# A change to a kernel

A Trainium2 kernel in Tile for eight cores. Each change is traced through the code before it is run; then its result is given, and at the end why.

## The inputs

From the reference program:

~~~python
kernel_name = 'mk_xattn_seq_d1_seqx_r2_2a8985'
def setup_float32(seed: int=0):
    np.random.seed(seed)
    _w = jnp.asarray
    def _rec_inputs():
        import jax
        import jax.numpy as jnp
        _rk = jax.random.key(0)
        x = -0.000125 + 0.9999 * jax.random.normal(jax.random.fold_in(_rk, 1), (8, 1024, 1024), jnp.float32)
        _lenS = 1024 - jax.random.randint(jax.random.fold_in(_rk, 7), (8,), 0, max(1, 1024 // 4) + 1, jnp.int32)
        _lenS2 = 64 - jax.random.randint(jax.random.fold_in(_rk, 8), (8,), 0, max(1, 64 // 4) + 1, jnp.int32)
        _ctx_1024P = jax.random.normal(jax.random.fold_in(_rk, 11), (8, 16, 512), jnp.float32)
        _ctx_1024c = jax.random.dirichlet(jax.random.fold_in(_rk, 511), 0.3 * jnp.ones((16,), jnp.float32), (8, 64))
        _ctx_1024t = jnp.einsum('bsk,bkd->bsd', _ctx_1024c, _ctx_1024P)
        _ctx_1024t = _ctx_1024t * jax.lax.rsqrt(jnp.mean(jnp.square(_ctx_1024t)) + 1e-12) * 0.953939
        ctx_1024 = 4.13588e-05 + 0.999923 * (_ctx_1024t + 0.3 * jax.random.normal(jax.random.fold_in(_rk, 611), (8, 64, 512), jnp.float32))
        return (x, ctx_1024)
    x, ctx_1024 = _rec_inputs()
    def _L0_xattn_setup():
        import jax, jax.numpy as jnp
        import numpy as np
        EPS = 1e-06
        def _rmsnorm(x, w):
            var = jnp.mean(jnp.square(x), axis=-1, keepdims=True)
            return x * jax.lax.rsqrt(var + EPS) * w
        key = jax.random.key(0)
        ks = jax.random.split(key, 6)
        B, N, M = (4, 2048, 1024)
        d_model, memory_dim = (1024, 512)
        hidden_states = jax.random.normal(ks[0], (B, N, d_model), dtype=jnp.float32)
        memory = jax.random.normal(ks[1], (B, M, memory_dim), dtype=jnp.float32)
        W_mem = jax.random.normal(ks[2], (d_model, memory_dim), dtype=jnp.float32) / np.sqrt(memory_dim)
        W_gate = jax.random.normal(ks[3], (d_model, 2 * d_model), dtype=jnp.float32) / np.sqrt(2 * d_model)
        b_gate = jax.random.normal(ks[4], (d_model,), dtype=jnp.float32) * 0.01
        norm_w = jnp.ones((d_model,), dtype=jnp.float32)
        return {'hidden_states': hidden_states, 'memory': memory, 'W_mem': W_mem, 'W_gate': W_gate, 'b_gate': b_gate, 'norm_w': norm_w}
    _L0_xattn_all = _L0_xattn_setup()
    _L0_xattn_in = {k: v for k, v in _L0_xattn_all.items() if k in ('W_mem', 'W_gate', 'b_gate', 'norm_w')}
    del _L0_xattn_all
    return {'x': x, 'ctx_1024': ctx_1024, 'L0_xattn_W_mem': _L0_xattn_in['W_mem'], 'L0_xattn_W_gate': _L0_xattn_in['W_gate'], 'L0_xattn_b_gate': _L0_xattn_in['b_gate'], 'L0_xattn_norm_w': _L0_xattn_in['norm_w']}
def setup_inputs():
    return {k: jnp.asarray(v).astype(jnp.bfloat16) for k, v in setup_float32(0).items()}
~~~

## The kernel

This version passes the check below.

~~~python
import concourse.bass as bass
from concourse import masks, mybir
from concourse.libnrt import get_dma_mask_from_physical, logical_to_physical_core_id
ALL = ("core_a", "core_b", "hbm")
BF = mybir.dt.bfloat16
F32 = mybir.dt.float32
I32 = mybir.dt.int32
ET = mybir.EngineType
AF = mybir.ActivationFunctionType
ALU = mybir.AluOpType
AX = mybir.AxisListType
EPS = 1e-6
CUT = 512
ORDER = (1, 2, 4, 5, 6, 3, 7)
GROUPS = (((1,), (2,), (4,), (5,), (6,), (3,), (7,)), ((1,), (2, 4), (5, 6), (3,), (7,)))
MW_ROWS = (slice(0, 64), slice(64, 128))
MP_ROWS = (slice(64, 128), slice(0, 64))
def input_shard_spec():
    return {
        "x": (ALL, None, None),
        "ctx_1024": ("core_a", None, None),
        "L0_xattn_W_mem": (("core_b", "hbm"), None),
        "L0_xattn_W_gate": ("hbm", None),
        "L0_xattn_b_gate": ("hbm",),
    }
def _peers(arm):
    base = arm.logical - arm.logical % 8
    found = []
    for q in range(8):
        phys = logical_to_physical_core_id(base + q, arm.node_id_4)
        found.append((q, phys, get_dma_mask_from_physical(arm.pa.phys, phys)))
    return found
def _split_masks(peers, n):
    return {q: ((1 << n) - 1) << (n * i) for i, (q, _, _) in enumerate(peers)}
def _single_masks(peers):
    taken = 0
    masks_of = {}
    for q, _, mask in sorted(peers, key=lambda p: bin(p[2]).count("1")):
        free = mask & ~taken
        masks_of[q] = free & -free
        taken |= masks_of[q]
    return [masks_of[q] for q, _, _ in peers]
def _halve(mask):
    bits = [1 << b for b in range(16) if mask >> b & 1]
    return sum(bits[::2]), sum(bits[1::2])
def kernel(tc, ins, outs):
    nc = tc.nc
    x, ctx = ins["x"], ins["ctx_1024"]
    w_mem, w_gate = ins["L0_xattn_W_mem"], ins["L0_xattn_W_gate"]
    b_gate, norm_w = ins["L0_xattn_b_gate"], ins["L0_xattn_norm_w"]
    out = outs[0]
    with (
        tc.sbuf_pool(name="keep", bufs=1) as keep,
        tc.sbuf_pool(name="work", bufs=2) as work,
        tc.psum_pool(name="psum", bufs=1) as psum,
    ):
        def tile(shape, name, dt=BF):
            return keep.tile(shape, dt, name=name)
        lands = [[tile([128, 1024], f"land{t}_{r}") for r in range(1, 8)] for t in range(8)]
        w1t = [tile([128, 4, 8, 128], f"w1t{g}") for g in range(2)]
        mp_own = tile([128, 2, 256], "mp_own")
        mp_far = tile([128, 6, 256], "mp_far")
        mwmp = tile([128, 1024], "mwmp")
        ident = tile([128, 128], "ident")
        warm = tile([128, 128], "warm")
        wms = tile([128, 2, 512], "wms")
        cx = tile([128, 2, 512], "cx")
        w2 = tile([128, 2, 1024], "w2")
        xs = [tile([128, 1024], f"x{t}") for t in range(2)]
        w1 = [keep.tile([128, 1024], BF, tag="ld", bufs=8, name=f"w1_{k}") for k in range(4)]
        bb = tile([128, 256], "bb")
        wb = tile([128, 1024], "wb")
        w2t = tile([128, 8, 256], "w2t")
        wms_t = tile([128, 4, 256], "wms_t")
        cx_t = tile([128, 4, 256], "cx_t")
        power_of = tile([128, 1], "power_of", F32)
        mp_o = tile([128, 8, 64], "mp_o")
        word = tile([128, 1], "word")
        said = tile([128, 1], "said")
        heard = [tile([128, 1], f"heard{k}") for k in range(6)]
        mp_p = tile([128, 4, 2, 64], "mp_p")
        p_mw = tile([64, 4, 256], "p_mw")
        def bank(tag, shape, dt, name):
            return psum.tile(shape, dt, tag=tag, bufs={"g": 4, "mc": 2}.get(tag, 1), name=name)
        with tc.manual_schedule(), tc.collective(
            replica_groups=[list(range(8))],
            shared_outs=[mp_far[:], mwmp[:], w1t[1][:]] + [h[:] for h in heard] + [l[:] for ls in lands for l in ls],
            sems=6 + len(GROUPS[0]) - 1 + len(GROUPS[1]) - 1,
        ) as cc:
            def exchange(width, n, dst, src, sem, alone=False):
                for arm in tc.SwitchCoreId([ET.Pool], n=128):
                    me = arm.logical % 8
                    first = me // width * width
                    peers = _peers(arm)[first:first + width]
                    if alone:
                        peers = [p for p in peers if p[0] != me]
                    own = _split_masks(peers, n)
                    cc.remote_dma_fused([
                        bass.RemoteDMATransfer(
                            dma_engine_mask=own[q],
                            src=src(q, me),
                            dst=bass.Dst(dst(me, q), rid=arm.pa.rid, pnc=phys % 8, write_sem=sem.sem),
                        )
                        for q, phys, _ in peers
                    ])
                cc.wait_inc(sem, n * (width - alone), acquire=[dst(0, 0) if width == 2 else dst(None, 0)])
            def share_w1(c):
                cols = slice(2 * c, 2 * c + 2)
                exchange(2, 16, lambda me, q: w1t[1][:, cols], lambda q, me: w1t[0][:, cols], cc.sems[2 + c], alone=True)
            def transposes(pt, src, n, base=0):
                for f in range(n):
                    nc.tensor.transpose(pt[:, f, :], src[:, (base + f) * 128:(base + f + 1) * 128], ident[:])
            nc.vector.memset(warm[:], 0.0)
            masks.make_identity(nc, ident[:])
            nc.gpsimd.memset(power_of[:], -0.5)
            cxr = ctx[:, :, :].rearrange("b m e -> (b m) e").rearrange("(j p) e -> p j e", p=128)
            wmr = w_mem[:, :].rearrange("(c p) e -> p c e", p=128)
            nc.sync.dma_start(out=cx[:, 0, :], in_=cxr[:, 0, :])
            nc.scalar.dma_start(out=cx[:, 1, :], in_=cxr[:, 1, :])
            nc.sync.dma_start(out=wms[:, 0, :], in_=wmr[:, 0, :])
            nc.scalar.dma_start(out=wms[:, 1, :], in_=wmr[:, 1, :])
            nc.scalar.dma_start(out=xs[0][:], in_=x[0, 0:128, :])
            def load_w1(k):
                nc.sync.dma_start(out=w1[k][:], in_=w_gate[k * 128:(k + 1) * 128, 0:1024])
            load_w1(0)
            load_w1(1)
            def load_w2(engine, ds):
                pid = engine.partition_id()
                hi, lo = (pid >> 1) & 1, pid & 1
                slot = engine.snap(hi * 256)
                starts = [engine.snap(1024 + (1 - hi if d & 2 else hi) * 512 + (1 - lo if d & 1 else lo) * 256) for d in ds]
                for d, cols in zip(ds, starts):
                    engine.dma_start(out=w2[:, :, 256 * d:256 * d + 256], in_=w_gate[bass.ds(slot, 256), bass.ds(cols, 256)].rearrange("(c p) d -> p c d", p=128))
                return pid, slot
            _, slot = load_w2(nc.sync, (0, 1, 2))
            pid, _ = load_w2(nc.scalar, (3,))
            mine = nc.scalar.snap((pid & 1) * 512)
            other = nc.scalar.snap(512 - (pid & 1) * 512)
            pid = nc.vector.partition_id()
            col0 = nc.vector.snap((pid & 3) * 64)
            half0 = nc.vector.snap((pid & 1) * 512)
            half1 = nc.vector.snap(512 - (pid & 1) * 512)
            hi, lo = (pid >> 1) & 1, pid & 1
            chunks = [nc.vector.snap(a * 4 + b * 2) for a in (hi, 1 - hi) for b in (lo, 1 - lo)]
            block0 = nc.vector.snap((pid & 1) * 4)
            block1 = nc.vector.snap(4 - (pid & 1) * 4)
            def spin(n):
                pw = bank("sc", [128, 128], F32, "pw")
                for _ in range(n):
                    nc.tensor.matmul(pw[:], warm[:], warm[:], start=True, stop=True)
            spin(19)
            for c in range(2):
                pt = bank("g", [128, 4, 128], BF, "pt")
                transposes(pt, cx[:, c, :], 4)
                nc.vector.tensor_copy(cx_t[:, :, c * 128:(c + 1) * 128], pt[:])
            for c in range(2):
                pt = bank("mc", [128, 4, 128], BF, "pt")
                transposes(pt, wms[:, c, :], 4)
                nc.vector.tensor_scalar(wms_t[:, :, c * 128:(c + 1) * 128], pt[:], 0.5, None, ALU.mult)
            for c in range(2):
                pm = bank("g", [128, 256], F32, "pm")
                for e in range(4):
                    nc.tensor.matmul(pm[:], wms_t[:, e, c * 128:(c + 1) * 128], cx_t[:, e, :], start=(e == 0), stop=(e == 3))
                (nc.vector.tensor_copy, nc.scalar.copy)[c](mp_own[:, c, :], pm[:])
            def place_of(me, q):
                if me is None:
                    return mp_far[:]
                d = (me ^ q) & 3
                return mp_far[:, 2 * d - 2:2 * d, :]
            exchange(4, 4, place_of, lambda q, me: mp_own[:], cc.sems[0], alone=True)
            def turn_w1(k):
                pt = bank("mc" if k == 1 else "g", [128, 8, 128], BF, "pt")
                transposes(pt, w1[k], 8)
                (nc.vector.tensor_copy if k % 2 else nc.scalar.copy)(w1t[0][:, k, :, :], pt[:])
            turn_w1(0)
            nc.gpsimd.memset(bb[:, 0:1], 0.0)
            nc.sync.dma_start(out=bb[:], in_=b_gate[bass.ds(slot, 256)].partition_broadcast(128))
            for k in range(2, 4):
                nc.gpsimd.memset(w1[k][:, 0:1], 0.0)
                load_w1(k)
            def transpose_x(t):
                pt = bank("tr", [128, 8, 128], BF, "pt")
                transposes(pt, xs[t], 8)
                xt = work.tile([128, 8, 128], BF, name="xt")
                (nc.scalar.copy if t else nc.vector.tensor_copy)(xt[:], pt[:])
                return xt
            xt = transpose_x(0)
            turn_w1(1)
            share_w1(0)
            nc.gpsimd.memset(xs[1][:, 0:1], 0.0)
            nc.sync.dma_start(out=xs[1][:], in_=x[0, 128:256, :])
            def scores(xt):
                ps = bank("sc", [128, 64], F32, "ps")
                for f in range(8):
                    nc.tensor.matmul(ps[:], xt[:, f, :], mp_o[:, f, :], start=(f == 0), stop=(f == 7))
                return ps
            def peak(ps):
                nm = work.tile([128, 1], F32, name="nm")
                nc.vector.tensor_reduce(nm[:], ps[:], AX.X, ALU.max, negate=True)
                return nm
            def power(ps, nm):
                pe = work.tile([128, 64], F32, name="pe")
                sm = work.tile([128, 1], F32, name="sm")
                nc.scalar.activation(pe[:], ps[:], AF.Exp, bias=nm[:], accum_out=sm[:])
                return pe, sm
            def invert(sm):
                rs = work.tile([128, 1], F32, name="rs")
                nc.vector.reciprocal(rs[:], sm[:])
                return rs
            def share(pe, rs, first=False):
                at = work.tile([128, 2, 64], BF, name="at")
                twice = pe[:].unsqueeze(1).to_broadcast([128, 2, 64])
                if first:
                    nc.vector.tensor_scalar(at[:], twice, rs[:], None, ALU.mult)
                else:
                    nc.scalar.mul(at[:], twice, rs[:])
                return at
            def turn(at):
                pa = bank("sc", [128, 128], BF, "pa")
                nc.tensor.transpose(pa[:], at[:].rearrange("p a b -> p (a b)"), ident[:])
                return pa
            def settle(pa):
                att = work.tile([128, 128], BF, name="att")
                nc.vector.tensor_copy(att[:], pa[:])
                return att
            def gate(pg, xt, h, fs):
                for f in fs:
                    nc.tensor.matmul(pg[:], xt[:, f, :], w1t[h][:, :, f, :], start=(f == 0), stop=False)
            def contexts(pgs, att):
                pcs = []
                for h in range(2):
                    s = slice(512 * h, 512 * h + 512)
                    rows = MW_ROWS[h]
                    nc.tensor.matmul(pgs[h][:].rearrange("p a b -> p (a b)"), att[rows, :], mwmp[rows, s], start=False, stop=True)
                    pc = bank("mc", [128, 512], F32, "pc")
                    rows = MP_ROWS[h]
                    nc.tensor.matmul(pc[:], att[rows, :], mwmp[rows, s], start=True, stop=True)
                    pcs.append(pc)
                return pcs
            def fuse(t, pgs, pcs, ps):
                fu = work.tile([128, 1024], BF, name="fu")
                u = work.tile([128, 1024], BF, name="u")
                sq = work.tile([128, 1024], BF, name="sq", bufs=1)
                ssq = work.tile([128, 2], F32, name="ssq")
                fw = work.tile([128, 1024], BF, name="fw")
                v = work.tile([128, 1], F32, name="v")
                rstd = work.tile([128, 1], F32, name="rstd")
                ths, at = [], None
                for h in range(2):
                    th = work.tile([128, 512], BF, name="th")
                    nc.scalar.activation(th[:], pgs[h][:].rearrange("p a b -> p (a b)"), AF.Tanh, scale=0.5)
                    ths.append(th)
                for h in range(2):
                    nc.vector.scalar_tensor_tensor(u[:, 512 * h:512 * h + 512], ths[h][:], 1.0, pcs[h][:], ALU.add, ALU.mult)
                lo, hi = slice(0, CUT), slice(CUT, 1024)
                nc.vector.tensor_tensor(fu[:, 0:512], u[:, 0:512], xs[t][:, bass.ds(half0, 512)], ALU.add)
                nc.gpsimd.tensor_tensor(fw[:, 0:512], fu[:, 0:512], wb[:, 0:512], ALU.mult)
                nc.vector.tensor_tensor(fu[:, 512:1024], u[:, 512:1024], xs[t][:, bass.ds(half1, 512)], ALU.add)
                nc.scalar.activation(sq[:, lo], fu[:, lo], AF.Square, scale=1.0 / 32.0, accum_out=ssq[:, 0:1])
                if ps is not None:
                    pe, sm = power(ps, peak(ps))
                nc.vector.scalar_tensor_tensor(sq[:, hi], fu[:, hi], 1.0 / 1024.0, fu[:, hi], ALU.mult, ALU.mult, accum_out=ssq[:, 1:2])
                if ps is not None:
                    at = share(pe, invert(sm))
                nc.vector.tensor_scalar(v[:], ssq[:, 0:1], ssq[:, 1:2], EPS, ALU.add, ALU.add)
                if t > 1:
                    nc.gpsimd.tensor_copy(said[:], heard[t - 2][:])
                nc.gpsimd.tensor_tensor(rstd[:], v[:], power_of[:], ALU.pow)
                nc.vector.tensor_tensor(fw[:, 512:1024], fu[:, 512:1024], wb[:, 512:1024], ALU.mult)
                return fw, rstd, at
            def group_of(t, q):
                return next(g for g in GROUPS[t > 0] if q in g)
            def sem_of(t, q):
                groups = GROUPS[t > 0]
                place = groups.index(group_of(t, q))
                if place == len(groups) - 1:
                    return cc.sems[(4, 5, 3)[t % 3]]
                return cc.sems[6 + (len(GROUPS[0]) - 1 if t % 2 else 0) + place]
            def call(t):
                told = heard[t]
                for arm in tc.SwitchCoreId([ET.Pool], n=128):
                    if arm.logical % 8 == 0:
                        peers = _peers(arm)
                        nc.gpsimd.memset(lands[t][2][:, 0:1], 0.0)
                        nc.gpsimd.tensor_copy(word[:], lands[t][2][:, 0:1])
                        cc.remote_dma_fused([
                            bass.RemoteDMATransfer(
                                dma_engine_mask=m, src=word[:],
                                dst=bass.Dst(told[:], rid=arm.pa.rid, pnc=phys % 8, write_sem=cc.sems[t % 3].sem),
                            )
                            for (q, phys, _), m in zip(peers, _single_masks(peers))
                        ])
                cc.wait_inc(cc.sems[t % 3], 1, acquire=[told[:]])
            def finish(t, fw, rstd):
                ot = work.tile([128, 1024], BF, name="ot", bufs=3)
                nc.vector.tensor_scalar(ot[:], fw[:], rstd[:], None, ALU.mult)
                rows = slice(t * 128, (t + 1) * 128)
                for arm in tc.SwitchCoreId([ET.Pool, ET.SP], n=128):
                    peers = _peers(arm)
                    me = arm.logical % 8
                    root = peers[0][1]
                    if me == 0:
                        nc.sync.dma_start(out=out[0, rows, :], in_=ot[:])
                        for q in ORDER:
                            group = group_of(t, q)
                            if q == group[0]:
                                n = sum(bin(get_dma_mask_from_physical(peers[p][1], root)).count("1") for p in group)
                                cc.wait_inc(sem_of(t, q), n, acquire=[lands[t][p - 1][:] for p in group])
                            nc.sync.dma_start(out=out[q, rows, :], in_=lands[t][q - 1][:])
                    else:
                        sem = sem_of(t, me)
                        if me % 2:
                            masks_of = _halve(peers[0][2])
                            cc.remote_dma_fused([
                                bass.RemoteDMATransfer(
                                    dma_engine_mask=masks_of[h],
                                    src=ot[:, 512 * h:512 * h + 512],
                                    dst=bass.Dst(lands[t][me - 1][:, 512 - 512 * h:1024 - 512 * h], rid=arm.pa.rid, pnc=root % 8, write_sem=sem.sem),
                                )
                                for h in range(2)
                            ])
                        else:
                            cc.remote_dma(
                                lands[t][me - 1][:], ot[:], remote_sem=sem,
                                pid=root % 8, routing_id=arm.pa.rid, dma_engine_mask=peers[0][2],
                            )
            def pair():
                return [bank("g", [128, 4, 128], F32, "pg") for _ in range(2)]
            def gate_part(pg, xt, h, i):
                for f in range(8):
                    nc.tensor.matmul(pg[:, 2 * i:2 * i + 2, :], xt[:, f, :], w1t[h][:, 2 * i:2 * i + 2, f, :], start=(f == 0 and i == 0), stop=False)
            def turn_w2(i):
                pt = bank("tr" if i else "g", [128, 4, 2, 128], BF, "pt")
                for f in range(4):
                    for c in range(2):
                        nc.tensor.transpose(pt[:, f, c, :], w2[:, c, (4 * i + f) * 128:(4 * i + f + 1) * 128], ident[:])
                (nc.scalar.copy, nc.vector.tensor_copy)[i](w2t[:, 4 * i:4 * i + 4, :], pt[:].rearrange("p f c n -> p f (c n)"))
            turn_w2(0)
            pgs = pair()
            for f in range(8):
                nc.tensor.matmul(pgs[0][:, 0, :], xt[:, f, :], w1t[0][:, 0, f, :], start=(f == 0), stop=False)
            turn_w2(1)
            for f in range(8):
                nc.tensor.matmul(pgs[0][:, 1, :], xt[:, f, :], w1t[0][:, 1, f, :], start=False, stop=False)
            for d, chunk in enumerate(chunks):
                src = mp_far[:, 2 * d - 2:2 * d, :] if d else mp_own[:]
                nc.vector.tensor_scalar(mp_o[:, bass.ds(chunk, 2), :], src[:, :, bass.ds(col0, 64)], 1.0 / 16.0, None, ALU.mult)
            for i, block in enumerate((block1, block0)):
                nc.vector.tensor_scalar(mp_p[:, :, i, :], mp_o[:, bass.ds(block, 4), :], 16.0, None, ALU.mult)
            def memory_part(pm, j, fs):
                for f in fs:
                    src = mp_far[:, f - 2, :] if f > 1 else mp_own[:, f, :]
                    nc.tensor.matmul(pm[:], src[:, j * 128:(j + 1) * 128], w2t[:, f, :], start=(f == 0), stop=(f == 7))
                if f == 7:
                    for i in range(2):
                        s = slice(64 * i, 64 * i + 64)
                        nc.vector.scalar_tensor_tensor(p_mw[:, 2 * j + i, :], pm[s, :], 2.0, bb[s, :], ALU.mult, ALU.add)
            def slot_of(me, q):
                if me is None:
                    return mwmp[:]
                h = (me ^ q) & 1
                o = 512 * h + (me >> 1 & 1) * 256
                return mwmp[MW_ROWS[h], o:o + 256]
            pms = [bank("mc", [128, 256], F32, "pm") for _ in range(2)]
            for j in range(2):
                memory_part(pms[j], j, range(2))
            memory_part(pms[0], 0, range(2, 8))
            turn_w1(2)
            turn_w1(3)
            share_w1(1)
            memory_part(pms[1], 1, range(2, 8))
            exchange(4, 4, slot_of, lambda q, me: p_mw[:, q % 4, :], cc.sems[1])
            nc.gpsimd.memset(wb[:, 0:1], 0.0)
            for t in range(2, 8):
                xs.append(keep.tile([128, 1024], BF, tag="ld", bufs=8, name=f"x{t}"))
                nc.gpsimd.memset(xs[t][:, 0:1], 0.0)
                nc.sync.dma_start(out=xs[t][:], in_=x[0, t * 128:(t + 1) * 128, :])
            gate_part(pgs[1], xt, 1, 0)
            ps = scores(xt)
            pe, sm = power(ps, peak(ps))
            nc.scalar.dma_start(out=wb[:, 0:512], in_=norm_w[bass.ds(mine, 512)].partition_broadcast(128))
            nc.scalar.dma_start(out=wb[:, 512:1024], in_=norm_w[bass.ds(other, 512)].partition_broadcast(128))
            at = share(pe, invert(sm), first=True)
            pt = bank("g", [128, 4, 128], BF, "pt")
            for f in range(4):
                nc.tensor.transpose(pt[:, f, :], mp_p[:, f, :, :].rearrange("p a b -> p (a b)"), ident[:])
            for h in range(2):
                rows, s = MP_ROWS[h], slice(512 * h, 512 * h + 512)
                nc.vector.tensor_copy(mwmp[rows, s], pt[rows].rearrange("p f c -> p (f c)"))
            gate_part(pgs[0], xt, 0, 1)
            att = settle(turn(at))
            nxt = transpose_x(1)
            gate_part(pgs[1], xt, 1, 1)
            pcs = contexts(pgs, att)
            for t in range(1, 8):
                xt = nxt
                ps = scores(xt)
                fw, rstd, at = fuse(t - 1, pgs, pcs, ps)
                pgs = pair()
                gate(pgs[0], xt, 0, range(8))
                if t < 7:
                    nxt = transpose_x(t + 1)
                n = 4 if t < 7 else 6
                gate(pgs[1], xt, 1, range(n))
                pa = turn(at)
                finish(t - 1, fw, rstd)
                if t > 1:
                    call(t - 2)
                att = settle(pa)
                gate(pgs[1], xt, 1, range(n, 8))
                pcs = contexts(pgs, att)
            fw, rstd, _ = fuse(7, pgs, pcs, None)
            finish(7, fw, rstd)
~~~

## The check

Each version is built for the chip and then run in the instruction-level simulator with its race detector on. The run must end, and the outputs must be finite and agree with the reference within bounds. A version can fail by a data race, a semaphore race, a deadlock, NaN or inf, wrong values, a read of memory that it has not written, or a refusal by the build. The simulator fills memory that was never written with NaN and refuses most reads of bytes that still belong to an earlier tile. Tile gives a tile its slot at its first write; tiles of one tag take their slots in the order in which the code first writes them, while other ready work may be reordered; a deadlock over slots is found when the kernel is built.

## Change 1, to the kernel above

~~~diff
--- before.py
+++ after.py
@@ -178,17 +178,24 @@
             for k in range(2, 4):
                 nc.gpsimd.memset(w1[k][:, 0:1], 0.0)
                 load_w1(k)
+            def take(t, pt):
+                xt = work.tile([128, 8, 128], BF, name="xt")
+                (nc.scalar.copy if t else nc.vector.tensor_copy)(xt[:], pt[:])
+                return xt
             def transpose_x(t):
                 pt = bank("tr", [128, 8, 128], BF, "pt")
                 transposes(pt, xs[t], 8)
-                xt = work.tile([128, 8, 128], BF, name="xt")
-                (nc.scalar.copy if t else nc.vector.tensor_copy)(xt[:], pt[:])
-                return xt
+                return take(t, pt)
             xt = transpose_x(0)
             turn_w1(1)
             share_w1(0)
-            nc.gpsimd.memset(xs[1][:, 0:1], 0.0)
-            nc.sync.dma_start(out=xs[1][:], in_=x[0, 128:256, :])
+            def load_x(t):
+                if t > 1:
+                    xs.append(keep.tile([128, 1024], BF, tag="ld", bufs=8, name=f"x{t}"))
+                nc.gpsimd.memset(xs[t][:, 0:1], 0.0)
+                nc.sync.dma_start(out=xs[t][:], in_=x[0, t * 128:(t + 1) * 128, :])
+            load_x(1)
+            load_x(2)
             def scores(xt):
                 ps = bank("sc", [128, 64], F32, "ps")
                 for f in range(8):
@@ -226,17 +233,21 @@
             def gate(pg, xt, h, fs):
                 for f in fs:
                     nc.tensor.matmul(pg[:], xt[:, f, :], w1t[h][:, :, f, :], start=(f == 0), stop=False)
-            def contexts(pgs, att):
-                pcs = []
+            def contexts(t, pgs, att):
+                pcs = [bank("mc", [128, 512], F32, "pc") for _ in range(2)]
+                pt = bank("tr", [128, 8, 128], BF, "pt") if t < 6 else None
+                def apply(rows, h, out, start):
+                    nc.tensor.matmul(out, att[rows, :], mwmp[rows, 512 * h:512 * h + 512], start=start, stop=True)
+                def half(rows):
+                    if pt is not None:
+                        for f in range(8):
+                            nc.tensor.transpose(pt[:, f, rows], xs[t + 2][rows, f * 128:(f + 1) * 128], ident[rows, rows])
                 for h in range(2):
-                    s = slice(512 * h, 512 * h + 512)
-                    rows = MW_ROWS[h]
-                    nc.tensor.matmul(pgs[h][:].rearrange("p a b -> p (a b)"), att[rows, :], mwmp[rows, s], start=False, stop=True)
-                    pc = bank("mc", [128, 512], F32, "pc")
-                    rows = MP_ROWS[h]
-                    nc.tensor.matmul(pc[:], att[rows, :], mwmp[rows, s], start=True, stop=True)
-                    pcs.append(pc)
-                return pcs
+                    apply(MW_ROWS[h], h, pgs[h][:].rearrange("p a b -> p (a b)"), False)
+                for h in range(2):
+                    apply(MP_ROWS[h], h, pcs[h][:], True)
+                    half(MW_ROWS[h])
+                return pcs, pt
             def fuse(t, pgs, pcs, ps):
                 fu = work.tile([128, 1024], BF, name="fu")
                 u = work.tile([128, 1024], BF, name="u")
@@ -371,10 +382,8 @@
             memory_part(pms[1], 1, range(2, 8))
             exchange(4, 4, slot_of, lambda q, me: p_mw[:, q % 4, :], cc.sems[1])
             nc.gpsimd.memset(wb[:, 0:1], 0.0)
-            for t in range(2, 8):
-                xs.append(keep.tile([128, 1024], BF, tag="ld", bufs=8, name=f"x{t}"))
-                nc.gpsimd.memset(xs[t][:, 0:1], 0.0)
-                nc.sync.dma_start(out=xs[t][:], in_=x[0, t * 128:(t + 1) * 128, :])
+            for t in range(3, 8):
+                load_x(t)
             gate_part(pgs[1], xt, 1, 0)
             ps = scores(xt)
             pe, sm = power(ps, peak(ps))
@@ -391,7 +400,7 @@
             att = settle(turn(at))
             nxt = transpose_x(1)
             gate_part(pgs[1], xt, 1, 1)
-            pcs = contexts(pgs, att)
+            pcs, pt = contexts(0, pgs, att)
             for t in range(1, 8):
                 xt = nxt
                 ps = scores(xt)
@@ -399,7 +408,7 @@
                 pgs = pair()
                 gate(pgs[0], xt, 0, range(8))
                 if t < 7:
-                    nxt = transpose_x(t + 1)
+                    nxt = take(t + 1, pt)
                 n = 4 if t < 7 else 6
                 gate(pgs[1], xt, 1, range(n))
                 pa = turn(at)
@@ -408,6 +417,6 @@
                     call(t - 2)
                 att = settle(pa)
                 gate(pgs[1], xt, 1, range(n, 8))
-                pcs = contexts(pgs, att)
+                pcs, pt = contexts(t, pgs, att)
             fw, rstd, _ = fuse(7, pgs, pcs, None)
             finish(7, fw, rstd)
~~~

### Trace

1. The hunks, in diff order:
   - `take(t, pt)` is split out of `transpose_x`. It holds the `xt` tile (pool `work`, 2 slots) and its copy.
   - `load_x(t)` replaces the inline loads. `load_x(2)` moves ahead of the score code. Tag `ld` (8 slots) is affected.
   - `contexts(t, pgs, att)` makes both `pc` tiles (tag `mc`, 2 banks) and a `pt` tile (tag `tr`, 1 bank) when t < 6. It issues the four context matmuls in a new order, with 64-row transposes of `xs[t + 2]` between them.
   - The later load loop becomes `range(3, 8)`.
   - The call `contexts(0, pgs, att)` now returns a pair.
   - In the loop, `take(t + 1, pt)` replaces `transpose_x(t + 1)`.
   - The last call becomes `contexts(t, pgs, att)`.

2. Are the `ld` slots still first written in a legal order? The first writes are `load_w1(0)` and `load_w1(1)`, then the memsets of w1_2 and w1_3, then the memset of x2 in `load_x(2)`, then x3 to x7. That is ten tiles in eight slots. w1_0 to w1_3 take slots 0-3 and x2 to x5 take slots 4-7. x6 follows w1_0, and x7 follows w1_1. Their last readers, the transposes in `turn_w1(0)` and `turn_w1(1)`, are emitted before either load. The order of first writes equals the old one. No cycle arises from the earlier x2, because its slot is free from the start.

3. Do `xs` indices line up? `xs` starts with two entries. `load_x(1)` skips the append, and `load_x(2)` appends index 2. The loop over 3..7 appends indices 3 to 7. `contexts(0)` reads `xs[2]` and `contexts(5)` reads `xs[7]`. Each is written by its own DMA after a memset of its first column, and both writes precede the reads in the code. The bytes are written under those names before any read.

4. Does each `take` get the right transpose? `contexts(0)` transposes x2, and t=1 runs `take(2, pt)`. In the middle, t=3 ends with `contexts(3)` on x5, and t=4 runs `take(5, pt)`. `contexts(5)` handles x7, and t=6 runs `take(7, pt)`. `contexts(6)` and `contexts(7)` have `pt = None`, and t=7 takes nothing. The indices close.

5. Can the single `tr` bank deadlock? Before `contexts(0)` the last `tr` tile is that of `transpose_x(1)`, whose ScalarE copy is emitted earlier. In iteration t, `take(t + 1, pt)` precedes `contexts(t)`, so the old bank is read before the new first write. The copy waits on the `xt` slot of two tiles back. At t=1 that is xt0, last read by `gate_part(pgs[1], xt, 1, 1)`, which is already issued. ScalarE work ahead of the copy depends on `scores(xt)`, which precedes it on TensorE. No cycle.

6. Do the `mc` banks hold? Both `pc` tiles are first written in list order. Their previous contents are read by `scalar_tensor_tensor(u...)` in `fuse(t - 1)`, emitted before `contexts(t)`. At t=0 the previous tiles are `pms`, already read in `memory_part`. Closed.

7. Are the half transposes legal in shape and value? `xs[t + 2][rows, f * 128:(f + 1) * 128]` is [64, 128], `ident[rows, rows]` is a [64, 64] diagonal block at the same start partition, and the output `pt[:, f, rows]` is [128, 64]. Starts 0 and 64 are legal tile rows. Element [col, f, row] is what the full transpose gave. For bf16 outputs the Trainium skill's PSUM page says that slots are written in aligned pairs; each run is 64 long, starts at byte 0 or 128 within its f block, and has unit step. Every pair is one whole word, so the second half does not damage the first by pairing. The bits cleared concern only the `tr` bank, where nothing accumulates.

8. Does the accumulation into `pgs` survive the reorder? `apply(MW_ROWS[h], h, pgs[h]..., False)` still follows all eight gate parts and uses `start=False`. The `pgs` tiles are in separate banks. Values stay.

9. Which row tiles write which banks? The issue order on TensorE within `contexts` for t < 6 is:
   - (a) rows 0-63 into `pgs[0]`;
   - (b) rows 64-127 into `pgs[1]`;
   - (c) rows 64-127 into `pcs[0]`;
   - (d) eight transposes, rows 0-63, into `pt`;
   - (e) rows 0-63 into `pcs[1]`;
   - (f) eight transposes, rows 64-127, into `pt`.

   (a) against (b), (c) against (d), and (e) against (f) are in different banks. (d) and (f) share one bank: [128, 8, 128] in bf16 is 2048 bytes, exactly one bank, and both write all 128 partitions, so all four quadrants.

10. What orders (f) after (d)? Both are on TensorE, in disjoint halves of the array rows. The Trainium skill's PSUM page states that different row tiles cannot access one PSUM bank at the same time, that software must synchronise them, and that such writes raise the collision error. Tile gives two TensorE instructions queue order only, which it counts as enough except across row tiles. No other engine reads `pt` between the two halves, so no wait lies between them.

11. Does (e) serve as a separator? It uses rows 0-63, like (d), so it follows (d) in that half. (f) uses rows 64-127, whose previous user is (c). The tensor-engine page says that matmuls on different row tiles overlap and that starts and ends keep program order. So (f) starts no earlier than (e), and (e) may start while the last transpose of (d) is still draining. Timing may keep the writes of (d) and (f) apart, as (e) must start first. However, monotone starts are not completion of (d), and no semaphore separates the two. The pair is not ordered in the sense the page requires.

12. Did the old code have such a pair? The old `transpose_x` used all 128 rows. Each `pc` bank got one row tile between reads. In a `pgs` bank, the 64-row matmul followed full-row gate matmuls, which occupy those rows too. Two disjoint row tiles in one bank without an intervening read are therefore new, and occur at every call for t = 0 to 5.

13. Remaining places: the early `load_x(2)` adds a Pool memset and an SP DMA, with no semaphore counts changed. No `wait_inc` is removed or added. `finish` and `call` are untouched.

14. Weighing: slots, indices, values and shapes close. The one open fault is `pt` written from row tile 0 and row tile 64 in one bank, first met in `contexts(0)`. The forecast is a PSUM bank conflict. The remaining chance of a pass rests on whether (e) counts as a separator of the halves.

Verdict before the run: it fails with a data race (chance of passing: 30 in 100).

### Result

The version failed with a data race.

~~~text
concourse.bass_interp.WorkerRaceCondition: Worker process crashed during simulation: 5 (exit code 1), 6 (exit code 1), 7 (exit code 1), 8 (exit code 1)
Worker 5 raised bass_rust.PsumBankConflict: PSUM bank conflict (core 4): PE WRITE(pt_1008) and the earlier PE WRITE(pt_1008) both use PSUM bank 7, partitions 0-31, and nothing orders them: the earlier instruction is PE instruction #374 and engine PE is only synchronized with PE instructions through #336. PSUM collision: two Tensor Engine matmuls from different row tiles (stationary operands at SBUF partitions 0 and 64, tiling mode 64x128) write the same PSUM bank quadrant (partitions 0-127 and 0-127) without ordering. The PE array runs different row tiles of one tiling mode concurrently; on tr [cut]
Prior Instruction I-1019 :  PE Matmult out=[dt.bfloat16@pt_1008_set+896:[[1024, 128], [1, 64]]] in=[dt.bfloat16@ident_164_set:[[128, 64], [1, 64]], dt.bfloat16@x2_575_set+896:[[1024, 64], [1, 128]]] start_tensor_calc=True stop_tensor_calc=True is_transpose=True tile_size=(64, 128) tile_position=(0, 0) ldweights=False  layer=timed_kernel
Current Instruction I-1021 :  PE Matmult out=[dt.bfloat16@pt_1008_set+64:[[1024, 128], [1, 64]]] in=[dt.bfloat16@ident_164_set+8256:[[128, 64], [1, 64]], dt.bfloat16@x2_575_set+65536:[[1024, 64], [1, 128]]] start_tensor_calc=True stop_tensor_calc=True is_transpose=True tile_size=(64, 128) tile_position=(64, 0) ldweights=False  layer=timed_kernel
Prior Instruction Traceback:
File "kernel.py", line 403, in kernel
pcs, pt = contexts(0, pgs, att)
File "kernel.py", line 249, in contexts
half(MW_ROWS[h])
File "kernel.py", line 244, in half
nc.tensor.transpose(pt[:, f, rows], xs[t + 2][rows, f * 128:(f + 1) * 128], ident[rows, rows])
~~~

## Trying a fix

Steps 9 to 11 found this fault: I-1019 is the f = 7 transpose of `half(MW_ROWS[0])` and I-1021 the f = 0 transpose of `half(MW_ROWS[1])`, both into `pt_1008`, bank 7. With all eight banks taken, each transpose must use every row.

~~~diff
--- before.py
+++ after.py
@@ -239,13 +239,13 @@
                 def apply(rows, h, out, start):
                     nc.tensor.matmul(out, att[rows, :], mwmp[rows, 512 * h:512 * h + 512], start=start, stop=True)
-                def half(rows):
+                def half(h):
                     if pt is not None:
-                        for f in range(8):
-                            nc.tensor.transpose(pt[:, f, rows], xs[t + 2][rows, f * 128:(f + 1) * 128], ident[rows, rows])
+                        for f in range(4 * h, 4 * h + 4):
+                            nc.tensor.transpose(pt[:, f, :], xs[t + 2][:, f * 128:(f + 1) * 128], ident[:])
                 for h in range(2):
                     apply(MW_ROWS[h], h, pgs[h][:].rearrange("p a b -> p (a b)"), False)
                 for h in range(2):
                     apply(MP_ROWS[h], h, pcs[h][:], True)
-                    half(MW_ROWS[h])
+                    half(h)
                 return pcs, pt
             def fuse(t, pgs, pcs, ps):
~~~

The `tr` bank now gets only 128-row transposes, four blocks after each `pcs` matmul, so no two row tiles meet there. Each `pcs` bank keeps one row tile, and `pgs` keeps full-row gates followed by one 64-row matmul, as in the passing kernel. All eight f blocks are still written before `take` reads them. Slots and counts do not move. The remaining risk is a fault hidden behind the first, such as one from the earlier `load_x(2)`; the trace's bookkeeping makes that small. Chance of passing: 90 in 100.

The patched version passed the check.

The pass shows that full-row transposes remove the conflict and that no second fault hid behind it in this check; the patched version was not run on a chip. The patch cures the fault and keeps the transposes inside `contexts`: four stand between the two `pcs` matmuls and four after the second. It gives up their split into row halves. "each transpose must use every row" is too strong: `"g": 4` banks against two per `pair()` leave room for a second `pt` tile, since `contexts` uses only one pair and the pair before it has been read by then.

## Why change 1 failed

The deciding rule is the one that step 10 takes from the Trainium skill's PSUM page: different row tiles may not access one bank at the same time, and software must order them. The matmul into `pcs[1]` creates no order that the checker accepts. Before the change, `transpose_x` used all 128 rows per transpose, so no such pair existed there.

On a chip, overlapping writes of this kind raise error 1004 or give wrong sums, by the same page; whether this pair would overlap despite the matmul between was not run.

The trace in hindsight. The forecast was right. Steps 9 to 11 decided it. The result settles step 11's doubt for the checker: the matmul into `pcs[1]` is no separator. The patched version passed with the slots, indices and loads as the trace had checked them.

Step 8, "follows all eight gate parts", fails at `contexts(0)`: there `pgs[0]` has received 8 + 8 + 8 = 24 matmuls and `pgs[1]` 16; eight holds for t = 1 to 7. Its conclusion stands.

Step 13, "adds a Pool memset and an SP DMA", is false: the x2 load moved, since the later loop shrank from `range(2, 8)` to `range(3, 8)`.

To carry over. When two TensorE writes, matmuls or transposes, come from different row tiles, check whether they write the same PSUM bank in a common quadrant. If they do, and both run in one tiling mode, give each row tile its own PSUM tile, use full rows, or put a real wait or an explicit drain between them, since Tile gives two TensorE writes queue order only.
